# A change to a kernel

A Trainium2 kernel in raw Bass. Each change is traced through the code before it is run; then its result is given, and at the end why.

## The inputs

From the reference program:

~~~python
kernel_name = 'mk_gnn_preln_d4_gnn_r64_5a35c5'
~~~

The reference program's inputs, by name, type and shape:

~~~text
x: float32 [10000, 512]
src: int32 [5000]
dst: int32 [5000]
edge_attr_128: float32 [5000, 128]
edge_type_8: int32 [5000]
edge_weight: float32 [5000]
L0_gnn_W1: float32 [640, 1280]
L0_gnn_b1: float32 [1280]
L0_gnn_W2: float32 [1280, 1280]
L0_gnn_b2: float32 [1280]
L0_gnn_W3: float32 [1792, 640]
L0_gnn_b3: float32 [640]
L0_gnn_W4: float32 [640, 512]
L0_gnn_b4: float32 [512]
L1_gnn_W: float32 [512, 512]
L1_gnn_a_src: float32 [8, 64]
L1_gnn_a_dst: float32 [8, 64]
L1_gnn_et_emb: float32 [8, 8]
L1_gnn_ln_gamma: float32 [512]
L1_gnn_ln_beta: float32 [512]
L2_gnn_W: float32 [512, 512]
L2_gnn_b: float32 [512]
L3_gnn_W_gcn: float32 [512, 128]
L3_gnn_b_gcn: float32 [128]
L3_gnn_W_fc: float32 [512, 128]
L3_gnn_b_fc: float32 [512]
~~~

## The kernel

This version passes the check below. Parts that the changes do not touch are left out, as marked.

~~~python
import concourse.bass as bass
from concourse import mybir
from contextlib import ExitStack
F32 = mybir.dt.float32
F32R = mybir.dt.float32r
# ... lines 6 to 11 stand in the diff
NODES = 10000
EDGES = 5000
F = 512
FE = 128
IN = F + FE
HID = 2 * IN
KF = F // P
KI = IN // P
KH = HID // P
HEADS = 8
HD = F // HEADS
GW = F // 2
HALF = IN // 2
GROUP = 4
NEW = P - 1
ET = 40
EG = ET // GROUP
ER = EG // 2
NT = 80
NG = NT // GROUP
NR = NG // 2
ROWS_E = ET * P
ROWS_N = NT * P
ROWS_T = ROWS_E + ET
# ... lines 36 to 38 left out
FAR = 1.0e6
LAST = ((0, 64), (64, 4))
assert (NG - 1) * GROUP * P + sum(n for _, n in LAST) * GROUP == NODES and len(LAST) == 2
assert ET * NEW >= EDGES and NT * P >= NODES and (ET - 1) * NEW < EDGES
def group_rows(table, g, cols):
    return table[bass.ds(g * (GROUP * P), GROUP * P), 0:cols].rearrange("(p j) f -> p j f", p=P)
def tiles(x, width=F):
    return [x[:, i // GROUP, i % GROUP, 0:width] for i in range(2 * GROUP)]
def over(ap, shape):
    return ap.broadcast_to(shape)
def layer_norm_stats(dve, rows, st, steps, base, var_ready):
    for i, row in enumerate(rows):
        dve.bn_stats(st["raw"][:, i, :], row).then_inc(steps, 1)
    dve.wait_ge(steps, base + len(rows))
    dve.sem_inc(st["go"], 1)
    for i in range(len(rows)):
        dve.bn_aggr(st["mv"][:, i, :], st["raw"][:, i, :]).then_inc(var_ready, 1)
def layer_norm_std(act, st, eps):
    return act.activation(st["std"][:, :], st["mv"][:, :, 1], ACT.Sqrt, bias=eps[:, 0:1])
def layer_norm_scale(dve, st, steps, base, norm_ready, times=None):
    dve.reciprocal(st["rstd"][:, :], st["std"][:, :]).then_inc(steps, 1)
# ... lines 60 to 67 left out
class Core:
# ... lines 69 to 77 left out
    def sem(self, name):
        self.sems.append(self.nc.alloc_semaphore(name))
        return self.sems[-1]
    def sb(self, stack, name, shape, dt=F32):
        return stack.enter_context(self.nc.sbuf_tensor(name, shape, dt))
    def ps(self, stack, name, shape):
        return stack.enter_context(self.nc.psum_tensor(name, shape, F32))
    def stats(self, stack, name):
        return {"go": self.sem(name + "_lngo"), "raw": self.sb(stack, name + "_raw", [P, 2 * GROUP, 6]),
# ... lines 87 to 90 left out
def split_on_act(act, raw, hi, loaded, count, hi_done):
    act.wait_ge(loaded, count)
    act.copy(hi, raw).then_inc(hi_done, 1)
def split_on_dve(dve, raw, hi, lo, hi_done, count, lo_done):
    dve.wait_ge(hi_done, count)
    dve.tensor_tensor(lo, raw, hi.bitcast(F32), ALU.subtract).then_inc(lo_done, 1)
def three(pe, out, a, b, first, last):
    (ah, al), (bh, bl) = a, b
    pe.matmul(out, ah, bh, start=first, stop=False)
    pe.matmul(out, ah, bl, start=False, stop=False)
# ... lines 101 to 108 stand in the diff
    onehot_ready, hist_read, hist_done = sem("a_onehot"), sem("a_hist_read"), sem("a_hist")
    count_ready, root_ready = sem("a_count"), sem("a_root")
# ... lines 111 to 119 stand in the diff
        wgt = sb("wgt", [P, ET])
        emb = sb("emb", [P, HEADS * HEADS])
# ... lines 122 to 145 stand in the diff
        b2c = sb("b2c", [P, KH])
        b2h, b2l = sb("b2h", [P, KH, P], F32R), sb("b2l", [P, KH, P], F32R)
        hist = core.ps(st, "a_hist_ps", [P, 2, 512])
        fold = core.ps(st, "a_fold_ps", [P, 4, 512])
        c2p = core.ps(st, "a_c2_ps", [P, 2, 512])
        by_block = lambda ap: ap.rearrange("p (k n) -> p k n", n=IN)
        X8 = l0["X"][:, :, :, :].rearrange("p b j f -> p (b j) f")
        W3raw = by_block(raw[:, :])
        W3h = by_block(l0["W1h"][:, :, :].rearrange("p k n -> p (k n)"))
        W3l = by_block(l0["W1l"][:, :, :].rearrange("p k n -> p (k n)"))
        W1raw = raw[:, :].rearrange("p (k n) -> p k n", n=HID)
        def blocks(engine, body):
            with engine.Fori(0, KH // 2 - 1) as it:
                for b in range(2):
                    body(it, b, True)
            body(KH // 2 - 1, 0, True)
            body(KH // 2 - 1, 1, False)
        assert 2 * (KH // 2 - 1) == 2 * GROUP
        with nc.Block() as block:
            @block.sync
            def _(sp):
# ... lines 167 to 213 stand in the diff
                    act.wait_ge(fold_ready, it * 2 + (b + 1))
                    for h in range(2):
                        act.copy(l0["W23h"][:, it * 2 + b, h * HALF:(h + 1) * HALF],
                                 fold[:, 2 * b + h, 0:HALF]).then_inc(fold_hi, 1)
                with act.Fori(0, KH // 2 - 1) as it:
                    for b in range(2):
                        body(it, b, True)
                act.wait_ge(var_ready, 2 * GROUP)
                layer_norm_std(act, stt, keep["eps"]).then_inc(std_ready, 1)
                body(KH // 2 - 1, 0, True)
# ... lines 224 to 236 stand in the diff
                pool.iota(slot_i[:, :], [[P, ET]], base=1, channel_multiplier=1).then_inc(iota_ready, 1)
                pool.iota(first_i[:, :], [[1, ET]], base=ROWS_E + 1, channel_multiplier=0).then_inc(iota_ready, 1)
                pool.memset(zeros[:, :], 0.0).then_inc(zero_ready, 1)
                pool.memset(ones[:, :], 1.0).then_inc(ones_ready, 1)
                pool.memset(keep["ident"][:, :], 1.0).then_inc(ident_ready, 1)
                pool.wait_ge(ident_ready, 1)
                pool.affine_select(out=keep["ident"][:, :], in_=keep["ident"][:, :], compare_op=ALU.is_equal, fill=0.0,
                                   base=0, pattern=[[-1, P]], channel_multiplier=1).then_inc(ident_ready, 1)
                pool.memset(keep["rows"][:, ROWS_E:], 0).then_inc(zero_ready, 1)
                pool.wait_ge(idx_loaded, 16 * 7)
                pool.sem_inc(go, 1)
                for i, x in enumerate(tiles(l0["X"])):
                    pool.indirect_dma_start(x, None, a["x"][:, :], bass.IndirectOffsetOnAxis(keep["src"][:, i:i + 1], 0),
                                            bounds_check=NODES - 1, oob_is_err=False).then_inc(x_loaded, 16)
            @block.vector
            def _(dve):
                n = 0
                def step(ins):
                    nonlocal n
# ... lines 256 to 265 stand in the diff
                for k, ids in enumerate((src_i, dst_i)):
                    step(dve.tensor_scalar(hl[:, 2 * k, :], ids[:, :], 2, 127, ALU.logical_shift_right, ALU.bitwise_and))
                    step(dve.tensor_scalar(within[:, :], ids[:, :], GROUP - 1, None, ALU.bitwise_and))
# ... lines 269 to 322 stand in the diff
                        step(dve.memset(fac, 1.0))
                    for k in types:
                        step(dve.tensor_scalar(pick[:, :], typ_i[:, :], float(k), None, ALU.is_equal))
                        step(dve.tensor_tensor(term[:, :, :], over(pick[:, :].unsqueeze(2), [P, ET, HEADS]),
                                               over(emb[:, k * HEADS:(k + 1) * HEADS].unsqueeze(1), [P, ET, HEADS]), ALU.mult))
# ... lines 328 to 335 stand in the diff
                dve.wait_ge(ln_step, 2 * GROUP)
                for i in range(2 * GROUP):
# ... lines 338 to 396 stand in the diff
                        pe.wait_ge(w3_lo, k // 2 + 1)
                    for h in range(2):
                        w = slice(h * HALF, (h + 1) * HALF)
                        mm = three(pe, c2p[:, h, 0:HALF], (b2h[:, k, :], b2l[:, k, :]), (W3h[:, k, w], W3l[:, k, w]),
                                   k == 0, k == KH - 1)
                mm.then_inc(c2_ready, 1)
                pe.wait_ge(ends_ready, 1)
# ... lines 404 to 412 stand in the diff
def layer0_edges(nc, core, a, keep, l0, T0):
    sem = core.sem
    idx_staged, go = sem("b_idx"), sem("b_go")
    x_loaded = [sem("b_x0"), sem("b_x1")]
    attr_loaded = [sem("b_attr0"), sem("b_attr1")]
    dve_init = sem("b_init")
    ln_step, var_ready, std_ready, norm_ready, h_ready = (sem("b_" + n) for n in ("lnstep", "var", "std", "norm", "h"))
    tp_ready, tp_free, hT_hi = sem("b_tp"), sem("b_tpfree"), sem("b_hThi")
# ... lines 421 to 427 left out
    with ExitStack() as st:
        sb = lambda n, s, d=F32: core.sb(st, "b_" + n, s, d)
        X = l0["X"]
        attr = sb("attr", [P, 2, GROUP, FE])
        idx = sb("idx", [P, 2 * GROUP], I32)
        stt = core.stats(st, "b")
        hTh, hTl = sb("hTh", [P, KI, GROUP * P], F32R), sb("hTl", [P, KI, GROUP * P], F32R)
        R = sb("R", [P, GROUP * P])
        Rh, Rl = sb("Rh", [P, KH, GROUP * P], F32R), sb("Rl", [P, KH, GROUP * P], F32R)
# ... lines 437 to 446 left out
        rows16 = keep["rows"]
        SW = (HALF, HALF + 2)
        with nc.Block() as block:
            @block.gpsimd
            def _(pool):
                with pool.Fori(0, ER) as r:
                    pool.tensor_copy(idx[:, :], keep["src"][:, bass.ds(r * (2 * GROUP) + 2 * GROUP, 2 * GROUP)]).then_inc(idx_staged, 1)
                    pool.wait_ge(idx_staged, r + 1)
                    pool.wait_ge(tp_ready, r * (2 * KI) + 2 * KI)
                    pool.sem_inc(go, 1)
                    for i in range(2 * GROUP):
                        pool.indirect_dma_start(X[:, i // GROUP, i % GROUP, :], None, a["x"][:, :],
                                                bass.IndirectOffsetOnAxis(idx[:, i:i + 1], 0),
                                                bounds_check=NODES - 1, oob_is_err=False).then_inc(x_loaded[i // GROUP], 16)
                    pool.wait_ge(x_loaded[0], r * 64 + 64)
                    pool.wait_ge(x_loaded[1], r * 64 + 64)
                    pool.sem_inc(go, 1)
            @block.sync
            def _(sp):
                for b in range(2):
                    sp.dma_start(attr[:, b, :, :], a["attr_win"][:, b, :, :]).then_inc(attr_loaded[b], 16)
                with sp.Fori(0, ER) as r:
                    for t in range(2 * GROUP):
                        if t == 3:
                            sp.wait_ge(tp_ready, r * (2 * KI) + 2 * KI)
# ... lines 472 to 474 left out
                        sp.dma_start(T0[bass.ds((r * (2 * GROUP) + t) * P, P), :], T[:, :]).then_inc(sum_stored, 16)
# ... lines 476 to 479 left out
            def _(act):
                def root(r):
                    act.wait_ge(var_ready, r * 8 + 8)
                    layer_norm_std(act, stt, keep["eps"]).then_inc(std_ready, 1)
                    act.wait_ge(norm_ready, r + 1)
                def norm_rows(first):
                    for i in (first, first + 1):
                        xi = X[:, i // GROUP, i % GROUP, :]
                        relu_norm(act, xi, xi, stt, i).then_inc(h_ready, 1)
                def transposed(r, b, chunks):
                    for c in chunks:
# ... lines 491 to 493 left out
                        act.copy(hTh[:, c, :], tp[:, (5 * b + c) % 2, :]).then_inc(hT_hi, 1)
# ... lines 495 to 608 left out
            def _(pe):
                def transpose(r, b, chunks):
                    for c in chunks:
# ... lines 612 to 617 left out
                        for j in range(GROUP):
                            rows = X[:, b, j, c * P:(c + 1) * P] if c < KF else attr[:, b, j, :]
# ... lines 620 to 680 left out
def layer0_nodes(nc, core, a, keep, T0, x1):
    sem = core.sem
    w3_loaded, w_loaded, w_hi, w_lo, init = sem("c_w3"), sem("c_w"), sem("c_whi"), sem("c_wlo"), sem("c_init")
    x_loaded = [sem("c_x0"), sem("c_x1")]
# ... lines 685 to 687 left out
    ln_step, var_ready, std_ready, norm_ready, h_ready = (sem("c_" + n) for n in ("lnstep", "var", "std", "norm", "h"))
# ... lines 689 to 694 left out
    GT = 2 * GROUP
    with ExitStack() as st:
        sb = lambda n, s, d=F32: core.sb(st, "c_" + n, s, d)
        X = sb("X", [P, 2, GROUP, F])
        XB = sb("XB", [P, 2, GROUP, XV])
        G = sb("G", [P, 2, GROUP, IN])
        idx = sb("idx", [P, GT], I32)
        stt = core.stats(st, "c")
        one = core.stats(st, "c1")
        hTh, hTl = sb("hTh", [P, 2, KF, GROUP * P], F32R), sb("hTl", [P, 2, KF, GROUP * P], F32R)
        U = sb("U", [P, 2, GROUP, IN])
        R = sb("R", [P, 2, GROUP * P])
        zh, zl = sb("zh", [P, 2, KI, GROUP * P], F32R), sb("zl", [P, 2, KI, GROUP * P], F32R)
        W3h, W3l = sb("W3h", [P, KF, IN], F32R), sb("W3l", [P, KF, IN], F32R)
# ... lines 709 to 713 left out
        W3raw = U[:, 0, :, :]
        W4raw = U[:, 1, :, :].rearrange("p j n -> p (j n)").rearrange("p (k n) -> p k n", k=KI)
        with nc.Block() as block:
            @block.sync
            def _(sp):
# ... lines 719 to 734 left out
                sp.dma_start(b3[:, :], a["L0_gnn_b3"].rearrange("(k p) -> p k", p=P),
                             allow_slow_non_contiguous=True).then_inc(w_loaded, 16)
# ... lines 737 to 781 left out
                    pool.tensor_copy(idx[:, :], keep["slot"][:, bass.ds(r * GT, GT)]).then_inc(idx_staged, 1)
# ... lines 783 to 795 left out
            def _(act):
                def root(r):
# ... lines 798 to 1001 left out
def layer1_messages(nc, core, a, keep, x1, msg, logit, match):
    sem = core.sem
# ... lines 1004 to 1006 left out
    x_loaded = [[sem(f"d_x{b}{n}") for n in ("src", "dst")] for b in range(2)]
# ... lines 1008 to 1013 left out
    with ExitStack() as st:
        sb = lambda n, s, d=F32: core.sb(st, "d_" + n, s, d)
        X = sb("X", [P, 2, 2, GROUP, XV])
        idx = sb("idx", [P, 2, 2 * GROUP], I32)
# ... lines 1018 to 1142 left out
                    dve.tensor_tensor(match[:, w, :], keep["rows"][:, g * (GROUP * P):(g + 1) * (GROUP * P)].rearrange("p (j q) -> p j q", q=P),
                                      over(keep["dst"][:, w].unsqueeze(2), [P, GROUP, P]), ALU.is_equal).then_inc(built, 1)
# ... lines 1145 to 1218 left out
    return dve.tensor_tensor(heads[:, :, :], over(keep["heads"][:, :].unsqueeze(1), [P, ET, ET]),
                             over(keep["dst"][:, 0:ET].unsqueeze(2), [P, ET, ET]), ALU.is_equal)
def layer1_sums(nc, core, a, keep, msg, logit, match, T1):
    sem = core.sem
# ... lines 1223 to 1231 left out
    CH = EG * HEADS
    CW = GROUP * P
    with ExitStack() as st:
        sb = lambda n, s, d=F32: core.sb(st, "e_" + n, s, d)
# ... lines 1236 to 1239 left out
        rows = sb("rows", [1, 4 * CH])
        before, after = sb("before", [1, CH + 1]), sb("after", [1, CH + 1])
# ... lines 1242 to 1246 left out
        zeros = sb("zeros", [P, GW + HEADS])
        heads = sb("heads", [P, ET, ET], F32R)
# ... lines 1249 to 1256 left out
        with nc.Block() as block:
            @block.sync
            def _(sp):
                chunks = a["dst_flat"].rearrange("o (g n) -> o g n", n=CW)
# ... lines 1261 to 1297 left out
            def _(dve):
# ... lines 1299 to 1338 left out
                def split(g, j):
                    dve.wait_ge(y_hi, g * GROUP + (j + 1))
                    dve.tensor_tensor(Yl[:, j, :], Y[:, j, 0, :], Yh[:, j, :].bitcast(F32), ALU.subtract).then_inc(y_lo, 1)
# ... lines 1342 to 1420 left out
def layer1_nodes(nc, core, a, keep, x1, T1, x2):
    sem = core.sem
    w_loaded = sem("n_w")
    RX, RG = 4, 3
    init = [sem(f"n_init{b}") for b in range(RG)]
    x_loaded = [sem(f"n_x{b}") for b in range(RX)]
# ... lines 1427 to 1432 left out
    with ExitStack() as st:
        sb = lambda n, s, d=F32: core.sb(st, "n_" + n, s, d)
        X = sb("X", [P, RX, GROUP, XV])
# ... lines 1436 to 1447 left out
        with nc.Block() as block:
# ... lines 1449 to 1491 left out
            def _(act):
# ... lines 1493 to 1505 left out
                def root(g, s, var, std):
# ... lines 1507 to 1535 left out
            def _(dve):
# ... lines 1537 to 1555 left out
                def add(g):
# ... lines 1557 to 1562 left out
                    dve.tensor_copy(O[:, g % 2, :, F:F + 2], over(keep["dis"][:, GROUP * g:GROUP * g + GROUP].unsqueeze(2), [P, GROUP, 2])
                                    ).then_inc(o_step, 1)
# ... lines 1565 to 1607 left out
def layer2_edges(nc, core, a, keep, x2, match, T2):
    sem = core.sem
    go = sem("f_go")
    x_loaded = [sem(f"f_x{j}") for j in range(GROUP)]
# ... lines 1612 to 1616 left out
    HW = W // 2
    with ExitStack() as st:
        sb = lambda n, s, d=F32: core.sb(st, "f_" + n, s, d)
        X = sb("X", [P, ET, XW])
        zeros = sb("zeros", [P, HW])
        heads = sb("heads", [P, ET, ET], F32R)
# ... lines 1623 to 1628 left out
        with nc.Block() as block:
# ... lines 1630 to 1661 left out
            def _(dve):
# ... lines 1663 to 1667 left out
                def split(t):
                    dve.wait_ge(y_hi, t + 1)
                    dve.tensor_tensor(Yl[:, t % GROUP, :], X[:, t, :], Yh[:, t % GROUP, :].bitcast(F32), ALU.subtract).then_inc(y_lo, 1)
# ... lines 1671 to 1716 left out
def layer2_nodes(nc, core, a, keep, x2, T2, x3, out):
    sem = core.sem
    w_loaded, w_hi, w_lo, init = sem("g_w"), sem("g_whi"), sem("g_wlo"), sem("g_init")
    idx_staged, go = sem("g_idx"), sem("g_go")
    RING = 4
    x_loaded = [sem(f"g_x{u}") for u in range(RING)]
# ... lines 1723 to 1730 left out
    with ExitStack() as st:
        sb = lambda n, s, d=F32: core.sb(st, "g_" + n, s, d)
        X = sb("X", [P, RING, GROUP, XW])
# ... lines 1734 to 1739 left out
        idx = sb("idx", [P, 2, GROUP], I32)
# ... lines 1741 to 1757 left out
        with nc.Block() as block:
            @block.sync
            def _(sp):
                def load(it, u):
                    sp.dma_start(X[:, u, :, :], group_rows(x2, it * RING + u, XW)).then_inc(x_loaded[u], 16)
                def body(it, u):
                    b = u % 2
                    sp.wait_ge(out_ready, it * 16 + (4 * u + 4 + GROUP))
                    sp.dma_start(group_rows(x3, it * RING + u, F), O[:, b, :, :]).then_inc(stored[b], 16)
                    sp.wait_ge(base_ready, it * RING + (u + 1 + 1))
                    if isinstance(it, int) and it * RING + u == NG - 1:
                        for p, n in LAST:
                            at = (NG - 1) * GROUP * P + p * GROUP
                            sp.dma_start(out[at:at + n * GROUP, :].rearrange("(p j) f -> p j f", p=n), B[p:p + n, b, :, :]
                                         ).then_inc(kept[b], 16)
                    else:
                        sp.dma_start(group_rows(out, it * RING + u, F), B[:, b, :, :]).then_inc(kept[b], 16)
                    if there(it, u, RING):
                        load(it + 1, u)
# ... lines 1777 to 1799 left out
                    pool.tensor_copy(idx[:, b, :], keep["slot2"][:, bass.ds(g * GROUP, GROUP)]).then_inc(idx_staged, 1)
# ... lines 1801 to 1806 left out
                def body(it, u):
                    if there(it, u, 3):
                        gather(*((it, 3) if u == 0 else (it + 1, u - 1)))
                    pool.wait_ge(out_ready, it * 16 + (4 * u + 4 + GROUP))
                    pool.wait_ge(kept[u % 2], it * 32 + 16 * (u // 2))
                    pool.sem_inc(go, 1)
                    pool.tensor_tensor(B[:, u % 2, :, :], O[:, u % 2, :, :], over(const[:, :].unsqueeze(1), [P, GROUP, F]),
                                       ALU.add).then_inc(base_ready, 1)
# ... lines 1815 to 1832 left out
                def body(it, u):
                    nxt = (it, u + 1) if u < 3 else (it + 1, 0)
                    two = (it, u + 2) if u < 2 else (it + 1, u - 2)
                    turn, norm = there(it, u, 1), there(it, u, 2)
                    if turn:
                        turned(*nxt, 0)
                    if turn:
                        turned(*nxt, 1)
                    if norm:
                        norm_rows(*two, (0, 1))
                        norm_rows(*two, (2,))
                    if turn:
                        turned(*nxt, 2)
                        turned(*nxt, 3)
                    if norm:
                        norm_rows(*two, (3,))
# ... lines 1849 to 1867 left out
                    dve.tensor_tensor(ns[:, u, :], ns[:, u, :], keep["dis2"][:, bass.ds(g * GROUP, GROUP)], ALU.add).then_inc(ns_step, 1)
# ... lines 1869 to 1951 left out
                def body(it, u):
                    nxt = (it, u + 1) if u < 3 else (it + 1, 0)
                    for j in range(GROUP):
                        product(it, u, j)
                        if there(it, u, 1):
                            for c in ((0,), (1,), (2, 3), ())[j]:
                                turn(*nxt, c)
# ... lines 1959 to 1968 left out
def layer3_edges(nc, core, a, keep, x3, match, out):
    sem = core.sem
    w_loaded, w_hi, w_lo, init = (sem("h_" + n) for n in ("w", "whi", "wlo", "init"))
    go, built = sem("h_go"), sem("h_built")
    x_loaded = [sem(f"h_x{j}") for j in range(GROUP)]
    ln_step, var_ready, std_ready, norm_ready, h_ready = (sem("h_" + n) for n in ("lnstep", "var", "std", "norm", "h"))
# ... lines 1975 to 1984 left out
    with ExitStack() as st:
        sb = lambda n, s, d=F32: core.sb(st, "h_" + n, s, d)
        X = sb("X", [P, ET, F])
        H = sb("H", [P, 2, GROUP, F])
        stt = core.stats(st, "h")
# ... lines 1990 to 1994 left out
        zeros = sb("zeros", [P, P])
        heads = sb("heads", [P, ET, ET], F32R)
# ... lines 1997 to 2021 left out
                def rows(g):
                    for t in range(g * GROUP, g * GROUP + GROUP):
                        if t >= GROUP:
                            pool.wait_ge(x_loaded[t % GROUP], 16 * (t // GROUP))
                            pool.sem_inc(go, 1)
                        pool.indirect_dma_start(X[:, t, :], None, x3[:, :], bass.IndirectOffsetOnAxis(keep["src"][:, t:t + 1], 0),
                                                bounds_check=ROWS_N - 1, oob_is_err=False).then_inc(x_loaded[t % GROUP], 16)
# ... lines 2029 to 2082 left out
                def body(g, b, turn, norm):
                    if turn:
                        for c in range(KF):
                            turned(g + 1, c)
                    act.wait_ge(sum_ready, g + 1)
                    act.wait_ge(z_ready, g * GROUP)
                    act.copy(Sh[:, :], sT[:, :]).then_inc(sum_hi, 1)
                    if norm:
                        root(g + 2, b)
                        norm_rows(g + 2, b, (0, 1))
                    if turn:
                        messages(g + 1)
                    if norm:
                        norm_rows(g + 2, b, (2, 3))
# ... lines 2097 to 2138 left out
                def body(g, b, turn, norm):
                    for j in range(GROUP):
                        if norm:
                            dve.wait_ge(x_loaded[j], g * 16 + 48)
                            stats(g + 2, b, j)
                        if turn:
                            turned(g + 1, j)
                    if norm:
                        mean(g + 2, b)
                    dve.wait_ge(sum_hi, g + 1)
                    dve.tensor_tensor(Sl[:, :], sT[:, :], Sh[:, :].bitcast(F32), ALU.subtract).then_inc(sum_lo, 1)
                    if norm:
                        scale(g + 2, b)
                    finish(g, b, 0)
                    finish(g, b, 1)
                    if turn:
                        weigh(g + 1)
                    finish(g, b, 2)
                    finish(g, b, 3)
# ... lines 2158 to 2202 left out
                def body(g, b, following, norm):
                    pe.wait_ge(y_out, g + 1)
                    pe.wait_ge(sum_lo, g)
                    for j in range(GROUP):
                        t = g * GROUP + j
                        own = match[:, bass.ds(t, 1), :].rearrange("p o q -> p (o q)").bitcast(F32)
                        head = heads[:, bass.ds(t, 1), :].rearrange("p o q -> p (o q)").bitcast(F32)
                        mm = pe.matmul(sT[:, j * P:(j + 1) * P], Y[:, j, :], own, start=True, stop=True)
                        if j == GROUP - 1:
                            mm.then_inc(sum_ready, 1)
                        mm = pe.matmul(cT[:, 0:ET], Y[:, j, :], head, start=False, stop=False)
                        if j == GROUP - 1:
                            mm.then_inc(y_read, 1)
                        if following:
                            turn(g + 1, 1 - b, j)
                    if following:
                        product(g + 1)
                    pe.wait_ge(sum_lo, g + 1)
                    out(g, 0)
                    out(g, 1)
                    if following:
                        turn_back(g + 1)
                    out(g, 2)
                    out(g, 3)
# ... lines 2227 to 2245 left out
        keep = {
            "src": core.sb(outer, "src", [P, ET + 2 * GROUP], I32), "dst": core.sb(outer, "dstk", [P, ET + 2 * GROUP], I32),
            "rows": core.sb(outer, "rows", [P, ROWS_E + GROUP * P], U16), "fac": core.sb(outer, "fac", [P, ET, HEADS]),
            "wgt": core.sb(outer, "wgt", [P, ET]), "ident": core.sb(outer, "ident", [P, P]), "eps": core.sb(outer, "eps", [P, 1]),
            "slot": core.sb(outer, "slot", [P, NT + 8], I32), "slot2": core.sb(outer, "slot2", [P, NT + 8], I32),
            "heads": core.sb(outer, "heads", [P, ET], I32), "goes": core.sb(outer, "goes", [P, ET], I32),
# ... lines 2252 to 2264 left out
            l0 = {"W1h": core.sb(w, "W1h", [P, KI, HID], F32R), "W1l": core.sb(w, "W1l", [P, KI, HID], F32R),
                  "W23h": core.sb(w, "W23h", [P, KH, IN], F32R), "W23l": core.sb(w, "W23l", [P, KH, IN], F32R),
                  "b1": core.sb(w, "b1", [P, KH]), "c2": core.sb(w, "c2", [P, IN]),
                  "X": core.sb(w, "b_X", [P, 2, GROUP, F])}
# ... lines 2269 to 2303 left out
    dst, src = np.asarray(inputs["dst"]), np.asarray(inputs["src"])
# ... lines 2305 to 2308 left out
    after = np.concatenate([nxt[1:, :ET], nxt[1:2, 1:]])
    after[0] = dw[0]
# ... lines 2311 to 2338 left out
~~~

## The check

Each version is built for the chip and then run in the instruction-level simulator with its race detector on. The run must end, and the outputs must be finite and agree with the reference within bounds. A version can fail by a data race, a semaphore race, a deadlock, NaN or inf, wrong values, a read of memory that it has not written, or a refusal by the build. The simulator fills memory that was never written with NaN and refuses most reads of bytes that still belong to an earlier tile.

## Change 1, to the kernel above

~~~diff
--- before.py
+++ after.py
@@ -6,6 +6,7 @@
 I32 = mybir.dt.int32
 U32 = mybir.dt.uint32
 U16 = mybir.dt.uint16
+BF16 = mybir.dt.bfloat16
 ALU = mybir.AluOpType
 ACT = mybir.ActivationFunctionType
 P = 128
@@ -101,8 +102,11 @@
     return pe.matmul(out, al, bh, start=False, stop=last)
 def prepare(nc, core, a, keep, l0):
     sem = core.sem
-    idx_loaded, small_loaded, w1_loaded, rows_loaded, packed = (sem("a_" + n) for n in ("idx", "small", "w1", "rows", "packed"))
+    idx_loaded, small_loaded, w1_loaded, packed = (sem("a_" + n) for n in ("idx", "small", "w1", "packed"))
+    rows_loaded = [sem("a_rows0"), sem("a_rows1")]
+    w3_free = sem("a_w3free")
     w3_loaded = [sem(f"a_w3p{q}") for q in range(5)]
+    b2_loaded = sem("a_b2")
     w2_loaded = [sem("a_w2l0"), sem("a_w2l1")]
     go, ends_ready, ends_done, ones_ready = sem("a_go"), sem("a_ends"), sem("a_endsdone"), sem("a_ones")
     iota_ready, zero_ready, ident_ready, dve_step = sem("a_iota"), sem("a_zero"), sem("a_ident"), sem("a_dve")
@@ -111,9 +115,9 @@
     w3_hi, w3_lo, w2_hi, w2_lo, w1_hi, w1_lo, b2_hi, b2_lo = (
         sem("a_" + n) for n in ("w3hi", "w3lo", "w2hi", "w2lo", "w1hi", "w1lo", "b2hi", "b2lo"))
     x_loaded, ln_step, var_ready, std_ready, norm_ready, x_normed = (sem("a_" + n) for n in ("x", "lnstep", "var", "std", "norm", "xnormed"))
-    fold_ready, fold_hi, fold_lo, c2_ready = sem("a_fold"), sem("a_fold_hi"), sem("a_fold_lo"), sem("a_c2")
+    fold_ready, fold_hi, fold_lo, c2_ready, c2_out = (sem("a_" + n) for n in ("fold", "fold_hi", "fold_lo", "c2", "c2out"))
     assert EG == KH
-    QR = ROWS_E // 4
+    QR = GROUP * P
     with ExitStack() as st:
         sb = lambda n, s, d=F32: core.sb(st, "a_" + n, s, d)
         dst_i, nxt_i, src_i, typ_i = (sb(n, [P, ET], I32) for n in ("dst", "nxt", "src", "typ"))
@@ -122,24 +126,25 @@
         hl = sb("hl", [P, 4, ET], I32)
         within = sb("within", [P, ET], I32)
         last = sb("last", [P, ET])
-        val = sb("val", [P, ET])
+        val = sb("val", [P, 4, ET], I32)
         iota_i = sb("iotai", [P, P], I32)
         iota_f = sb("iotaf", [P, P])
         slot_i = sb("sloti", [P, ET], I32)
         first_i = sb("firsti", [P, ET], I32)
         goes, head_ends, head_i, ends = sb("goes", [P, ET]), sb("headends", [P, ET]), sb("headi", [ET, 1], I32), sb("ends", [ET, 1])
-        at_head, move, val2 = sb("athead", [P, ET]), sb("move", [P, ET]), sb("val2", [P, ET])
-        rowed = sb("rowed", [P, GROUP, 2 * NT])
+        at_head, move = sb("athead", [P, ET]), sb("move", [P, ET])
+        rowed = sb("rowed", [P, GROUP, 4 * NT], BF16)
         pick = sb("pick", [P, ET])
         term = sb("term", [P, ET, HEADS])
-        onehot = sb("onehot", [P, 4, GROUP, P])
-        zeros = sb("zeros", [P, 2 * NT])
+        total = term[:, :, :].rearrange("p t h -> p (t h)")[:, 0:2 * NT]
+        onehot = sb("onehot", [P, 4, GROUP, P], BF16)
+        zeros = sb("zeros", [P, 4 * NT], BF16)
         ones = sb("ones", [P, 2])
         stt = core.stats(st, "ax")
         found = sb("found", [P, NT])
         far = sb("far", [P, NT])
         root = sb("root", [P, NT])
-        rows32 = onehot[:, :, :, :].rearrange("p a j q -> p (a j q)")[:, 0:QR].bitcast(I32)
+        rows32 = sb("rows32", [P, 2, QR], I32)
         raw = sb("raw", [P, KI * HID])
         W2m = sb("W2m", [P, 2, KH, P])
         W2h, W2l = sb("W2h", [P, 2, KH, P], F32R), sb("W2l", [P, 2, KH, P], F32R)
@@ -167,47 +172,56 @@
                 for q in range(5):
                     sp.dma_start(W3raw[:, 2 * q:2 * q + 2, :], a["L0_gnn_W3"][F + 2 * P * q:F + 2 * P * (q + 1), :]
                                  .rearrange("(k p) n -> p k n", p=P)).then_inc(w3_loaded[q], 16)
-                for q in range(4):
-                    if q:
-                        sp.wait_ge(packed, q)
-                    sp.dma_start(rows32, a["dst_row"][:, q * QR:(q + 1) * QR].broadcast_to([P, QR])).then_inc(rows_loaded, 16)
+                for k in range(2):
+                    sp.dma_start(W2m[:, k, :, :], a["W2T"][:, k * P:(k + 1) * P].rearrange("(k p) m -> p k m", p=P)
+                                 ).then_inc(w2_loaded[k], 16)
+                for tile, n in ((dst_i, "dst_win"), (nxt_i, "dst_next"), (src_i, "src_count"), (typ_i, "type_win"),
+                                (keep["src"], "src_win"), (keep["dst"], "dst_wide")):
+                    sp.dma_start(tile[:, :], a[n]).then_inc(idx_loaded, 16)
+                sp.dma_start(keep["heads"][:, :], a["dst_win"][0:1, :].broadcast_to([P, ET])).then_inc(idx_loaded, 16)
+                sp.dma_start(head_i[:, :], a["dst_win"][0:1, :].rearrange("o t -> t o"), allow_slow_non_contiguous=True).then_inc(small_loaded, 16)
+                sp.dma_start(wgt[:, :], a["weight_win"]).then_inc(small_loaded, 16)
+                sp.dma_start(emb[:, :], a["L1_gnn_et_emb"].rearrange("(o k) h -> o (k h)", o=1).broadcast_to([P, HEADS * HEADS])
+                             ).then_inc(small_loaded, 16)
+                def rows(q):
+                    if q >= 2:
+                        sp.wait_ge(packed, q - 1)
+                    sp.dma_start(rows32[:, q % 2, :], a["dst_row"][:, q * QR:(q + 1) * QR].broadcast_to([P, QR])).then_inc(rows_loaded[q % 2], 16)
+                sp.dma_start(l0["b1"][:, :], a["L0_gnn_b1"].rearrange("(k p) -> p k", p=P),
+                             allow_slow_non_contiguous=True).then_inc(small_loaded, 16)
                 for k in range(2, KH):
                     sp.wait_ge(w2_lo, k - 1)
                     sp.dma_start(W2m[:, k % 2, :, :], a["W2T"][:, k * P:(k + 1) * P].rearrange("(k p) m -> p k m", p=P)
                                  ).then_inc(w2_loaded[k % 2], 16)
+                    rows(k - 2)
                     if k == 3:
                         sp.wait_ge(w3_lo, 5)
                         sp.dma_start(W1raw, a["L0_gnn_W1"].rearrange("(k p) n -> p k n", p=P)).then_inc(w1_loaded, 16)
+                for q in range(KH - 2, KH):
+                    rows(q)
             @block.scalar
             def _(act):
-                act.dma_start(dst_i[:, :], a["dst_win"]).then_inc(idx_loaded, 16)
-                act.dma_start(nxt_i[:, :], a["dst_next"]).then_inc(idx_loaded, 16)
-                act.dma_start(src_i[:, :], a["src_count"]).then_inc(idx_loaded, 16)
-                act.dma_start(typ_i[:, :], a["type_win"]).then_inc(idx_loaded, 16)
-                act.dma_start(keep["src"][:, :], a["src_win"]).then_inc(idx_loaded, 16)
-                act.dma_start(keep["dst"][:, :], a["dst_wide"]).then_inc(idx_loaded, 16)
-                act.dma_start(keep["heads"][:, :], a["dst_win"][0:1, :].broadcast_to([P, ET])).then_inc(idx_loaded, 16)
-                act.dma_start(head_i[:, :], a["dst_win"][0:1, :].rearrange("o t -> t o"), allow_slow_non_contiguous=True).then_inc(small_loaded, 16)
-                act.dma_start(wgt[:, :], a["weight_win"]).then_inc(small_loaded, 16)
-                act.dma_start(emb[:, :], a["L1_gnn_et_emb"].rearrange("(o k) h -> o (k h)", o=1).broadcast_to([P, HEADS * HEADS])
-                              ).then_inc(small_loaded, 16)
                 act.dma_start(b2c[:, :], a["L0_gnn_b2"].rearrange("(k p) -> p k", p=P),
-                              allow_slow_non_contiguous=True).then_inc(small_loaded, 16)
-                act.dma_start(l0["b1"][:, :], a["L0_gnn_b1"].rearrange("(k p) -> p k", p=P),
-                              allow_slow_non_contiguous=True).then_inc(small_loaded, 16)
-                for k in range(2):
-                    act.dma_start(W2m[:, k, :, :], a["W2T"][:, k * P:(k + 1) * P].rearrange("(k p) m -> p k m", p=P)
-                                  ).then_inc(w2_loaded[k], 16)
-                act.wait_ge(small_loaded, 80)
+                              allow_slow_non_contiguous=True).then_inc(b2_loaded, 16)
+                act.wait_ge(b2_loaded, 16)
                 act.copy(b2h[:, :, :], over(b2c[:, :].unsqueeze(2), [P, KH, P])).then_inc(b2_hi, 1)
                 def split(it, b):
                     act.wait_ge(w2_loaded[b], it * 16 + 16)
                     act.copy(W2h[:, b, :, :], W2m[:, b, :, :]).then_inc(w2_hi, 1)
-                split(0, 0)
+                def split1(chunks):
+                    for k in chunks:
+                        act.wait_ge(w3_free, k + 1)
+                        act.copy(l0["W1h"][:, k, :], W1raw[:, k, :]).then_inc(w1_hi, 1)
                 for q in range(5):
                     act.wait_ge(w3_loaded[q], 16)
                     act.copy(W3h[:, 2 * q:2 * q + 2, :], W3raw[:, 2 * q:2 * q + 2, :]).then_inc(w3_hi, 1)
-                def body(it, b, more):
+                split(0, 0)
+                def body(it, b, more, tail=False):
+                    if tail:
+                        split1(range(KI - 2))
+                        act.wait_ge(count_ready, 1)
+                        act.activation(root[:, :], found[:, :], ACT.Sqrt).then_inc(root_ready, 1)
+                        split1((KI - 2,))
                     if more:
                         act.wait_ge(fold_ready, it * 2 + b)
                         split(*((it, 1) if b == 0 else (it + 1, 0)))
@@ -224,13 +238,12 @@
                 act.wait_ge(norm_ready, 1)
                 for i, x in enumerate(tiles(l0["X"])):
                     relu_norm(act, x, x, stt, i).then_inc(x_normed, 1)
-                body(KH // 2 - 1, 1, False)
-                act.wait_ge(count_ready, 1)
-                act.activation(root[:, :], found[:, :], ACT.Sqrt).then_inc(root_ready, 1)
                 act.wait_ge(w1_loaded, 16)
-                act.wait_ge(hist_done, 1)
-                for k in range(KI):
-                    act.copy(l0["W1h"][:, k, :], W1raw[:, k, :]).then_inc(w1_hi, 1)
+                body(KH // 2 - 1, 1, False, tail=True)
+                split1((KI - 1,))
+                act.wait_ge(c2_ready, 1)
+                for h in range(2):
+                    act.copy(l0["c2"][:, h * HALF:(h + 1) * HALF], c2p[:, h, 0:HALF]).then_inc(c2_out, 1)
             @block.gpsimd
             def _(pool):
                 pool.iota(iota_i[:, :], [[1, P]], base=0, channel_multiplier=0).then_inc(iota_ready, 1)
@@ -256,10 +269,21 @@
                     n += 1
                     ins.then_inc(dve_step, 1)
                     dve.wait_ge(dve_step, n)
-                def spread(q):
-                    dve.wait_ge(rows_loaded, 16 * (q + 1))
-                    dve.tensor_copy(keep["rows"][:, q * QR:(q + 1) * QR], rows32).then_inc(packed, 1)
+                def spread(it, b):
+                    dve.wait_ge(rows_loaded[b], it * 16 + 16)
+                    dve.tensor_copy(keep["rows"][:, bass.ds((it * 2 + b) * QR, QR)], rows32[:, b, :]).then_inc(packed, 1)
                 step(dve.memset(keep["eps"][:, :], EPS))
+                def split(it, b):
+                    dve.wait_ge(w2_hi, it * 2 + (b + 1))
+                    dve.tensor_tensor(W2l[:, b, :, :], W2m[:, b, :, :], W2h[:, b, :, :].bitcast(F32), ALU.subtract).then_inc(w2_lo, 1)
+                dve.wait_ge(b2_hi, 1)
+                dve.tensor_tensor(b2l[:, :, :], over(b2c[:, :].unsqueeze(2), [P, KH, P]), b2h[:, :, :].bitcast(F32),
+                                  ALU.subtract).then_inc(b2_lo, 1)
+                for q in range(5):
+                    dve.wait_ge(w3_hi, q + 1)
+                    dve.tensor_tensor(W3l[:, 2 * q:2 * q + 2, :], W3raw[:, 2 * q:2 * q + 2, :],
+                                      W3h[:, 2 * q:2 * q + 2, :].bitcast(F32), ALU.subtract).then_inc(w3_lo, 1)
+                split(0, 0)
                 dve.wait_ge(iota_ready, 3)
                 dve.wait_ge(idx_loaded, 16 * 7)
                 step(dve.tensor_copy(iota_f[:, :], iota_i[:, :]))
@@ -269,54 +293,68 @@
                     step(dve.tensor_scalar(hl[:, 2 * k + 1, :], ids[:, :], 9, 2, ALU.logical_shift_right, ALU.logical_shift_left))
                     step(dve.tensor_tensor(hl[:, 2 * k + 1, :], hl[:, 2 * k + 1, :], within[:, :], ALU.add))
                 step(dve.tensor_tensor(last[:, :], dst_i[:, :], nxt_i[:, :], ALU.not_equal))
-                step(dve.tensor_tensor(val[:, :], last[:, :], slot_i[:, :], ALU.mult))
+                step(dve.tensor_tensor(val[:, 0, :], last[:, :], slot_i[:, :], ALU.mult))
                 step(dve.tensor_tensor(at_head[:, :], dst_i[:, :], keep["heads"][:, :], ALU.is_equal))
                 step(dve.tensor_tensor(move[:, :], first_i[:, :], slot_i[:, :], ALU.subtract))
                 step(dve.tensor_tensor(move[:, :], move[:, :], at_head[:, :], ALU.mult))
                 step(dve.tensor_tensor(move[:, :], move[:, :], slot_i[:, :], ALU.add))
-                step(dve.tensor_tensor(val2[:, :], last[:, :], move[:, :], ALU.mult))
+                step(dve.tensor_tensor(val[:, 1, :], last[:, :], move[:, :], ALU.mult))
+                step(dve.tensor_scalar(val[:, 2:4, :], val[:, 0:2, :], P - 1, None, ALU.bitwise_and))
+                step(dve.tensor_scalar(val[:, 0:2, :], val[:, 0:2, :], 7, None, ALU.logical_shift_right))
                 dve.tensor_tensor(head_ends[:, :], last[:, :], at_head[:, :], ALU.mult).then_inc(ends_ready, 1)
                 dve.wait_ge(ends_ready, 1)
                 step(dve.tensor_tensor(goes[:, :], last[:, :], head_ends[:, :], ALU.subtract))
                 step(dve.tensor_scalar(goes[:, :], goes[:, :], -FAR, FAR, ALU.mult, ALU.add))
                 step(dve.tensor_tensor(keep["goes"][:, :], dst_i[:, :], goes[:, :], ALU.add))
-                spread(0)
-                dve.wait_ge(b2_hi, 1)
-                dve.tensor_tensor(b2l[:, :, :], over(b2c[:, :].unsqueeze(2), [P, KH, P]), b2h[:, :, :].bitcast(F32),
-                                  ALU.subtract).then_inc(b2_lo, 1)
-                spread(1)
-                def split(it, b):
-                    dve.wait_ge(w2_hi, it * 2 + (b + 1))
-                    dve.tensor_tensor(W2l[:, b, :, :], W2m[:, b, :, :], W2h[:, b, :, :].bitcast(F32), ALU.subtract).then_inc(w2_lo, 1)
-                split(0, 0)
-                for q in range(5):
-                    dve.wait_ge(w3_hi, q + 1)
-                    dve.tensor_tensor(W3l[:, 2 * q:2 * q + 2, :], W3raw[:, 2 * q:2 * q + 2, :],
-                                      W3h[:, 2 * q:2 * q + 2, :].bitcast(F32), ALU.subtract).then_inc(w3_lo, 1)
-                    if q in (1, 3):
-                        spread(q // 2 + 2)
-                def body(it, b, more, stat=False):
+                def body(it, b, more, stat=False, tail=False):
                     g = it * 2 + b
                     if more:
                         split(*((it, 1) if b == 0 else (it + 1, 0)))
-                    if stat:
-                        dve.bn_stats(stt["raw"][:, bass.ds(g, 1), :].rearrange("p o c -> p (o c)"),
-                                     X8[:, bass.ds(g, 1), :].rearrange("p o f -> p (o f)")).then_inc(ln_step, 1)
                     dve.wait_ge(hist_read, g)
                     for q, (part, width) in enumerate(((0, P), (1, NT), (2, P), (3, NT))):
                         cols = over(hl[:, part, bass.ds(g * GROUP, GROUP)].unsqueeze(2), [P, GROUP, width])
                         dve.tensor_tensor(onehot[:, q, :, 0:width], over(iota_f[:, 0:width].unsqueeze(1), [P, GROUP, width]),
                                           cols, ALU.is_equal).then_inc(onehot_ready, 1)
-                    dve.wait_ge(onehot_ready, g * 6 + 4)
-                    for k, v in enumerate((val, val2)):
+                    dve.wait_ge(onehot_ready, g * 8 + 4)
+                    for k in range(4):
                         dve.tensor_tensor(rowed[:, :, k * NT:(k + 1) * NT], onehot[:, 3, :, 0:NT],
-                                          over(v[:, bass.ds(g * GROUP, GROUP)].unsqueeze(2), [P, GROUP, NT]),
+                                          over(val[:, k, bass.ds(g * GROUP, GROUP)].unsqueeze(2), [P, GROUP, NT]),
                                           ALU.mult).then_inc(onehot_ready, 1)
+                    if tail:
+                        dve.wait_ge(hist_done, 1)
+                        dve.tensor_scalar(found[:, :], hist[:, 0, 0:NT], 1.0, None, ALU.add).then_inc(count_ready, 1)
+                        split1(range(KI - 2))
+                        dve.wait_ge(root_ready, 1)
+                        step(dve.reciprocal(keep["dis"][:, 0:NT], root[:, :]))
+                        slots()
+                        split1((KI - 2,))
                     for h in range(2):
                         dve.wait_ge(fold_hi, it * 4 + (2 * b + h + 1))
                         dve.tensor_tensor(l0["W23l"][:, it * 2 + b, h * HALF:(h + 1) * HALF], fold[:, 2 * b + h, 0:HALF],
                                           l0["W23h"][:, it * 2 + b, h * HALF:(h + 1) * HALF].bitcast(F32),
                                           ALU.subtract).then_inc(fold_lo, 1)
+                    if stat:
+                        dve.wait_ge(x_loaded, 16 * 2 * GROUP)
+                        dve.bn_stats(stt["raw"][:, bass.ds(g, 1), :].rearrange("p o c -> p (o c)"),
+                                     X8[:, bass.ds(g, 1), :].rearrange("p o f -> p (o f)")).then_inc(ln_step, 1)
+                    if tail:
+                        split1((KI - 1,))
+                    else:
+                        spread(it, b)
+                def split1(chunks):
+                    for k in chunks:
+                        dve.wait_ge(w1_hi, k + 1)
+                        dve.tensor_tensor(l0["W1l"][:, k, :], W1raw[:, k, :], l0["W1h"][:, k, :].bitcast(F32),
+                                          ALU.subtract).then_inc(w1_lo, 1)
+                def slots():
+                    step(dve.tensor_scalar(total, hist[:, 1, 0:2 * NT], float(P), None, ALU.mult))
+                    step(dve.tensor_tensor(total, total, hist[:, 1, 2 * NT:4 * NT], ALU.add))
+                    step(dve.tensor_scalar(keep["has"][:, 0:NT], total[:, 0:NT], 0.0, None, ALU.is_gt))
+                    step(dve.tensor_scalar(far[:, :], keep["has"][:, 0:NT], -FAR, FAR - 1.0, ALU.mult, ALU.add))
+                    step(dve.tensor_tensor(keep["dis2"][:, :], keep["dis"][:, :], keep["dis"][:, :], ALU.mult))
+                    step(dve.tensor_tensor(keep["dish"][:, :], keep["dis"][:, :], keep["has"][:, :], ALU.mult))
+                    step(dve.tensor_tensor(keep["slot"][:, 0:NT], total[:, 0:NT], far[:, :], ALU.add))
+                    step(dve.tensor_tensor(keep["slot2"][:, 0:NT], total[:, NT:2 * NT], far[:, :], ALU.add))
                 fac = keep["fac"][:, :, :]
                 def factors(types):
                     if 0 in types:
@@ -328,8 +366,6 @@
                         step(dve.tensor_tensor(fac, fac, term[:, :, :], ALU.add))
                     if HEADS - 1 in types:
                         step(dve.tensor_tensor(fac, fac, over(wgt[:, :].unsqueeze(2), [P, ET, HEADS]), ALU.mult))
-                dve.wait_ge(x_loaded, 16 * 2 * GROUP)
-                dve.wait_ge(packed, 4)
                 with dve.Fori(0, KH // 2 - 1) as it:
                     for b in range(2):
                         body(it, b, True, True)
@@ -338,59 +374,61 @@
                     dve.bn_aggr(stt["mv"][:, i, :], stt["raw"][:, i, :]).then_inc(var_ready, 1)
                 dve.wait_ge(std_ready, 1)
                 layer_norm_scale(dve, stt, ln_step, 2 * GROUP + 1, norm_ready)
+                dve.wait_ge(small_loaded, 64)
                 factors(range(HEADS // 2))
                 body(KH // 2 - 1, 0, True)
                 factors(range(HEADS // 2, HEADS))
-                body(KH // 2 - 1, 1, False)
                 step(dve.tensor_copy(keep["wgt"][:, :], wgt[:, :]))
                 step(dve.memset(keep["wgt"][0:1, :], 0.0))
-                dve.wait_ge(hist_done, 1)
-                dve.tensor_scalar(found[:, :], hist[:, 0, 0:NT], 1.0, None, ALU.add).then_inc(count_ready, 1)
-                dve.wait_ge(root_ready, 1)
-                step(dve.reciprocal(keep["dis"][:, 0:NT], root[:, :]))
-                step(dve.tensor_scalar(keep["has"][:, 0:NT], hist[:, 1, 0:NT], 0.0, None, ALU.is_gt))
-                step(dve.tensor_scalar(far[:, :], keep["has"][:, 0:NT], -FAR, FAR - 1.0, ALU.mult, ALU.add))
                 step(dve.memset(keep["slot"][:, :], 1 << 20))
                 step(dve.memset(keep["slot2"][:, :], 1 << 20))
                 step(dve.memset(keep["dis"][:, NT:NT + 8], 0.0))
                 step(dve.memset(keep["has"][:, NT:NT + 8], 0.0))
-                step(dve.tensor_tensor(keep["dis2"][:, :], keep["dis"][:, :], keep["dis"][:, :], ALU.mult))
-                step(dve.tensor_tensor(keep["dish"][:, :], keep["dis"][:, :], keep["has"][:, :], ALU.mult))
-                step(dve.tensor_tensor(keep["slot"][:, 0:NT], hist[:, 1, 0:NT], far[:, :], ALU.add))
-                step(dve.tensor_tensor(keep["slot2"][:, 0:NT], hist[:, 1, NT:2 * NT], far[:, :], ALU.add))
-                for k in range(KI):
-                    dve.wait_ge(w1_hi, k + 1)
-                    dve.tensor_tensor(l0["W1l"][:, k, :], W1raw[:, k, :], l0["W1h"][:, k, :].bitcast(F32),
-                                      ALU.subtract).then_inc(w1_lo, 1)
+                spread(KH // 2 - 1, 1)
+                body(KH // 2 - 1, 1, False, tail=True)
                 dve.wait_ge(ends_done, 1)
+                dve.wait_ge(c2_out, 2)
                 step(dve.tensor_scalar(ends[:, :], c2p[0:ET, 1, 400:401], -FAR, FAR, ALU.mult, ALU.add))
                 step(dve.tensor_tensor(keep["head_goes"][:, :], head_i[:, :], ends[:, :], ALU.add))
-                dve.wait_ge(c2_ready, 1)
-                for h in range(2):
-                    step(dve.tensor_copy(l0["c2"][:, h * HALF:(h + 1) * HALF], c2p[:, h, 0:HALF]))
             @block.tensor
             def _(pe):
+                def fold_part(b, chunks):
+                    for k in chunks:
+                        for h in range(2):
+                            w = slice(h * HALF, (h + 1) * HALF)
+                            mm = three(pe, fold[:, 2 * b + h, 0:HALF], (W2h[:, b, k, :], W2l[:, b, k, :]),
+                                       (W3h[:, k, w], W3l[:, k, w]), k == 0, k == KH - 1)
+                    return mm
+                def places(g):
+                    pe.wait_ge(onehot_ready, g * 8 + 8)
+                    for j in range(GROUP):
+                        pe.matmul(hist[:, 0, 0:NT], onehot[:, 0, j, :], onehot[:, 1, j, 0:NT], start=False, stop=False)
+                        mm = pe.matmul(hist[:, 1, 0:4 * NT], onehot[:, 2, j, :], rowed[:, j, :], start=False, stop=False)
+                    mm.then_inc(hist_read, 1)
                 def body(it, b, more):
                     g = it * 2 + b
                     pe.wait_ge(w2_lo, g + 1)
                     pe.wait_ge(fold_lo, it * 4 + (2 * b + 2))
-                    for h in range(2):
-                        w = slice(h * HALF, (h + 1) * HALF)
-                        for k in range(KH):
-                            if h == 0 and k % 2 == 0:
-                                pe.wait_ge(w3_lo, k // 2 + 1)
-                            mm = three(pe, fold[:, 2 * b + h, 0:HALF], (W2h[:, b, k, :], W2l[:, b, k, :]),
-                                       (W3h[:, k, w], W3l[:, k, w]), k == 0, k == KH - 1)
-                    mm.then_inc(fold_ready, 1)
-                    pe.wait_ge(onehot_ready, g * 6 + 6)
-                    for j in range(GROUP):
-                        pe.matmul(hist[:, 0, 0:NT], onehot[:, 0, j, :], onehot[:, 1, j, 0:NT], start=False, stop=False)
-                        mm = pe.matmul(hist[:, 1, 0:2 * NT], onehot[:, 2, j, :], rowed[:, j, :], start=False, stop=False)
-                    mm.then_inc(hist_read, 1)
+                    if more:
+                        fold_part(b, range(KH)).then_inc(fold_ready, 1)
+                        places(g)
+                        return
+                    for k in range(0, KH, 2):
+                        mm = fold_part(b, (k, k + 1))
+                        if k == KH - 2:
+                            mm.then_inc(fold_ready, 1)
+                            pe.sem_inc(w3_free, 1)
+                        else:
+                            mm.then_inc(w3_free, 1)
+                        if k == 2:
+                            places(g)
+                            pe.matmul(hist[:, 0, 0:NT], zeros[:, 0:P], zeros[:, 0:NT], start=False, stop=True)
+                            mm = pe.matmul(hist[:, 1, 0:4 * NT], zeros[:, 0:P], zeros[:, 0:4 * NT], start=False, stop=True)
+                            mm.then_inc(hist_done, 1)
                 pe.sem_inc(fold_lo, 4)
                 pe.wait_ge(zero_ready, 1)
                 pe.matmul(hist[:, 0, 0:NT], zeros[:, 0:P], zeros[:, 0:NT], start=True, stop=False)
-                pe.matmul(hist[:, 1, 0:2 * NT], zeros[:, 0:P], zeros[:, 0:2 * NT], start=True, stop=False)
+                pe.matmul(hist[:, 1, 0:4 * NT], zeros[:, 0:P], zeros[:, 0:4 * NT], start=True, stop=False)
                 pe.wait_ge(b2_lo, 1)
                 for k in range(KH):
                     if k % 2 == 0:
@@ -404,9 +442,6 @@
                 pe.wait_ge(ones_ready, 1)
                 pe.matmul(c2p[0:ET, 1, 400:402], head_ends[:, :], ones[:, :], start=True, stop=True).then_inc(ends_done, 1)
                 blocks(pe, body)
-                pe.matmul(hist[:, 0, 0:NT], zeros[:, 0:P], zeros[:, 0:NT], start=False, stop=True)
-                mm = pe.matmul(hist[:, 1, 0:2 * NT], zeros[:, 0:P], zeros[:, 0:2 * NT], start=False, stop=True)
-                mm.then_inc(hist_done, 1)
 def turn_plan(r, t):
     during = ((0, 1), (2, 3), (4,), ())[t % GROUP]
     return (r, 1, during) if t < GROUP else (r + 1, 0, during)
~~~

### Trace

1. Hunks in order.
- A BF16 name is added.
- `rows_loaded` is split in two; `w3_free`, `b2_loaded` and `c2_out` are new; QR goes from 1280 to 512.
- `val` becomes [P,4,ET] I32; `rowed`, `onehot` and `zeros` become bf16; `total` is a view of `term`; `rows32` gets its own tile.
- sync takes the index and small loads and the row chunks.
- scalar reorders its splits, and `split1` overwrites W1h chunk by chunk.
- vector reorders, splits slot values into high and low parts, and moves the histogram tail and the W1l split into the last body.
- tensor gets `fold_part` and `places`, and releases W3 pairs through `w3_free` in the last body.

2. Space: `val` +480 B and `val2` −160 B; `rowed` (4·320·2 = 2560) and `zeros` (640) are unchanged; `onehot` −4096 B; `rows32` +4096 B. Growth is about 320 B per partition, and the total cannot be formed from the printed lines.

3. Does bf16 lose slot numbers? Slots reach 5120+40 = 5160. The high part `>> 7` is at most 40 and the low part `P - 1` mask at most 127, both exact in bf16, as are the 0/1 onehots. Products accumulate in fp32 PSUM. `rowed` blocks are k=0,1 high and k=2,3 low; `slots()` forms `total` as 128·hist[0:160] + hist[160:320], so columns 0:80 are the first value and 80:160 the second. 320 fp32 is 1280 B, inside one bank. The add takes one PSUM input. Values hold.

4. Histogram counts: each group adds 4+4 = 8 to `onehot_ready`. Vector waits `g * 8 + 4`, tensor `g * 8 + 8`: 8 at g=0, 40 at g=4, 80 at g=9. `dve.wait_ge(hist_read, g)` guards reuse of `onehot` and `rowed`. The opening zero matmuls with start=True cover 0:4*NT. Closed.

5. Row chunks: q = 0..9 at 512 columns covers 5120 = ROWS_E. Load q waits `packed >= q-1`, meaning spreads 0..q-2 finished, and q-2 was the last user of slot q%2. `spread` waits 16·(it+1) on its own semaphore: q=0 gives 16, q=5 gives 48, q=9 gives 80. The explicit `spread(KH // 2 - 1, 1)` does q=9 and the tail body skips it.

6. Can sync and vector block each other? At k, sync waits `w2_lo >= k-1`, then `rows(k-2)` waits `packed >= k-3`. Vector body g needs W2 load g+1, behind `rows(g-2)`, which needs spread g-4, from an earlier body. `spread(g)` needs `rows(g)`, issued for g up to 7 at k=g+2 after `w2_lo >= g+1`, reached before body g's end, and for g = 8 and 9 after the loop over k. For k=3, `w3_lo` 5 arrives before the loop. No cycle.

7. Loads: seven increments on `idx_loaded` (112) and four on `small_loaded`, waited in full as 64 before `factors`. `b2c` has its own semaphore and is waited for. X is waited for before `bn_stats`, which still runs in eight bodies, so `ln_step` reaches 8. `wgt`, `emb` and `head_i` are read only after 64.

8. Tail order: `dis[:, NT:]`, `has[:, NT:]`, `slot` and `slot2` are memset before the tail body, so `dis2` and `dish` read written bytes. `total` overlays `term`, whose last use in `factors` closed with a `step` wait.
- Scalar: three `split1` chunks, `count_ready`, Sqrt, chunk 3, the fold copies, chunk 4.
- Vector: `hist_done`, `count_ready`, chunks 0..2, `root_ready`, `slots`, chunk 3, the fold parts, chunk 4.
- Tensor reaches `places(9)` at k=2 with `onehot_ready` 80 coming from work before vector's `hist_done` wait. No deadlock.

9. c2: scalar reads c2p after `c2_ready` and after `fold_ready` 10, which follows the ends matmul on the in-order matmul stream. Vector reads bank 1 only after `c2_out` 2, so the two readers never meet in a bank.

10. W1h over W3h: chunk k of 1280 columns is W3 blocks 2k and 2k+1. Tensor does pairs k=0,2,4,6 with `mm.then_inc(w3_free, 1)`, giving values 1..4 on completion. The last pair gives `mm.then_inc(fold_ready, 1)` and then `pe.sem_inc(w3_free, 1)`. Raw reuse is covered by `w3_lo` 5 before the W1 load.

11. Does the fifth increment release chunk 4 early? Scalar runs `split1((KI - 1,))` only after its tail body has waited `fold_ready` 10, which the last matmul itself posts. Chunk 4 is ordered. Closed.

12. Can the same increment satisfy an earlier wait? The Trainium skill's PSUM page states that a semaphore operation is executed on the sequencer, which waits only for dispatch of earlier matmuls, and that the queue to TensorE is 64 deep. Between the k=6 pair's last matmul and `pe.sem_inc` lie 12 matmuls (2 blocks × 2 halves × 3), which fit in that queue. No wait stands between them: at k=8 nothing is waited for. So the sequencer increment may land while pair k=6 is in flight, with `w3_free` at 3.

13. Scalar's `split1((KI - 2,))` waits `w3_free >= 4`. Values 1,2,3 plus the standalone increment make 4 without pair k=6's own. Scalar would then write W1h[:, 3, :], blocks 6 and 7, under the matmuls reading them. Does another wait cover it? Before it scalar waits only `count_ready`, from `hist_done`, issued after k=2. Nothing orders scalar behind pair 6, and `fold_ready` 10 comes later. The wait can be met by two different sets of increments.

14. The printed standalone increments elsewhere use their own `go` semaphores, or `fold_lo` before any matmul; none trails engine increments of the same semaphore. Whether the simulator's detector orders this one behind the matmuls is not shown.

15. Forecast: values, counts, row buffers and the deadlock question close. The one open place is `w3_free`, where a dispatch-time increment is mixed with completion-time increments ahead of the wait for 4. That is a semaphore race first, with a W1h data race as its consequence. If the detector treats the increment as ordered behind the matmuls, the riskiest access, scalar's W1h overwrite, is closed by `act.wait_ge(w3_free, k + 1)` and the version passes.

Verdict before the run: it fails with a semaphore race (chance of passing: 45 in 100).

### Result

The version failed with a semaphore race.

~~~text
SemaphoreRace: PE (I-1065) increments semaphore 106:a_w3free from 4 to 5 and is not ordered after Activation (I-201)'s wait for it >= 1, which can be met by PE (I-1005) (incremented it to 1) and also by this update: on hardware the wait may pass after either.
~~~

## Trying a fix

Steps 12 and 13 found it: PE (I-1065) is `pe.sem_inc(w3_free, 1)`, the printed 4 to 5, unordered even against Activation (I-201)'s wait for 1. The last pair needs another completion signal; step 11 names it, `fold_ready` 10, already waited before chunk 4.

~~~diff
--- before.py
+++ after.py
@@ -211,5 +211,6 @@
                 def split1(chunks):
                     for k in chunks:
-                        act.wait_ge(w3_free, k + 1)
+                        if k < KI - 1:
+                            act.wait_ge(w3_free, k + 1)
                         act.copy(l0["W1h"][:, k, :], W1raw[:, k, :]).then_inc(w1_hi, 1)
                 for q in range(5):
@@ -418,5 +419,4 @@
                         if k == KH - 2:
                             mm.then_inc(fold_ready, 1)
-                            pe.sem_inc(w3_free, 1)
                         else:
                             mm.then_inc(w3_free, 1)
~~~

Only four matmul completions now raise `w3_free`, and scalar waits for 1 to 4. Chunk 4 runs after `fold_ready` 10 from the last matmul, so its W3 blocks are free, and vector's W1l write still waits for `w1_hi` 5. No buffer or other count changes. The remaining risk is a second fault hidden behind the first, in the row buffers, the bf16 histogram or the space total. Chance of passing: 84 in 100.

The patched version passed the check.

The run confirms that the patched version passes in the simulator; it was not run on a chip. The patch cures the fault: the standalone increment is gone, and chunk 4 rests on `fold_ready` 10, which scalar already waited for. It adds no order and gives up no overlap and no part of the change. The two hunks were tested only together. The printed lines show no other place to mend.

## Why change 1 failed

The deciding rule comes from the Trainium skill's PSUM page: the sequencer runs a semaphore operation once earlier engine instructions are dispatched, not completed. A chip could be harmed (not run): the wait for 4 may pass while pair 6 still reads W3 blocks 6 and 7, and scalar overwrites them. Before the change, W1 was split only after `act.wait_ge(hist_done, 1)`, which followed all folds.

The trace in hindsight. The forecast was right, by the right cause. Steps 12 and 13 decided it. Step 13 worked the wait for 4; the message names the wait for >= 1, with the same standalone increment. Step 14 left open whether the detector orders that increment behind the matmuls; the result settles that it does not. Step 11's closing of chunk 4 by `fold_ready` 10 is what the repair relies on. The patched version keeps the row ring, the bf16 histogram and the tail order, so steps 3 to 9 are borne out for the simulator only.

To carry over. When a hand-off semaphore is raised by engine instructions with `then_inc`, look for a standalone `sem_inc` on it, since that one can land before earlier engine instructions complete and meet an earlier wait. Where all the increments are of 1, as here, it is safe only if, for each wait that does not count it, it is ordered after that wait or after the increments that the wait counts.
